# A change to a kernel

A Trainium2 kernel in raw Bass for eight cores. Each change is traced through the code before it is run; then its result is given, and at the end why.

## The inputs

From the reference program:

~~~python
kernel_name = 'mk_sandwich_d1_jaxref_1024_8fa582'
~~~

The reference program's inputs, by name, type and shape, before any split over the cores:

~~~text
L0_attn_x: float32 [8, 4096, 1024]
L0_ffn_slot_init: float32 [64, 1024]
L0_ffn_w1: float32 [2048, 512]
L0_ffn_b1: float32 [512]
L0_ffn_w2: float32 [512, 64]
L0_ffn_b2: float32 [64]
L0_ffn_tau: float32 [1]
L0_ffn_Wih: float32 [3072, 1024]
L0_ffn_Whh: float32 [3072, 1024]
L0_ffn_bih: float32 [3072]
L0_ffn_bhh: float32 [3072]
L0_ffn_wq: float32 [1024, 256]
L0_ffn_bq: float32 [256]
L0_ffn_wk: float32 [1024, 256]
L0_ffn_bk: float32 [256]
L0_ffn_wv: float32 [1024, 1024]
L0_ffn_bv: float32 [1024]
L0_ffn_ln_g: float32 [1024]
L0_ffn_ln_b: float32 [1024]
L0_ffn_wvp: float32 [1024, 1024]
L0_ffn_bvp: float32 [1024]
L0_ffn_wo: float32 [1024, 1024]
L0_ffn_bo: float32 [1024]
~~~

## The kernel

This version passes the check below. Parts that the changes do not touch are left out, as marked.

~~~python
import numpy as np
import ml_dtypes
import concourse.bass as bass
import concourse.mybir as mybir
from concourse.bass_utils import run_bass_kernel_spmd
from contextlib import ExitStack
F32 = mybir.dt.float32
BF16 = mybir.dt.bfloat16
AF = mybir.ActivationFunctionType
OP = mybir.AluOpType
AX = mybir.AxisListType.X
P = 128
NT = 32
NP = NT // 2
D = 1024
H = 512
NS = 64
DQ = 256
EPS = 1e-5
NCORES = 8
NX1 = 5
NPAIRED = 12
NX3 = 8
GC = 4
NW = 3
NSP = 4
NMID = 3
NCHUNK = 52
NG = NCHUNK // GC
ROWS = ("bhr", "bhz", "bhn", "bir", "biz", "bin", "bv", "bvp", "g", "b", "bo")
NROW = 2 * len(ROWS)
SELECT = {"r": ("bhr", "bir"), "z": ("bhz", "biz"), "hn": ("bhn",), "in": ("bin",), "bv": ("bv",),
          "bvp": ("bvp",), "g": ("g",), "b": ("b",), "bo0": 0, "bo1": 1}
NSEL = len(SELECT)
def _build():
    nc = bass.Bass("TRN2", target_bir_lowering=False, dynamic_dma_scratch_size=4096)
    def din(name, shp, dt=F32):
        return nc.dram_tensor(name, shp, dt, kind="ExternalInput").ap()
    x_d = din("x", [NT * P, D])
    out_d = nc.dram_tensor("out", [NT * P, D], F32, kind="ExternalOutput").ap()
# ... lines 41 to 50 left out
    x2_d = nc.dram_tensor("x2", [2 * NSP * P, D], F32, kind="Internal").ap()
# ... lines 52 to 60 left out
    def row(ap, n, parts):
        return ap.rearrange("(o j) -> o j", o=1).broadcast_to((parts, n))
    es = ExitStack()
    with es:
        sbt = lambda name, shp, dt=F32: es.enter_context(nc.sbuf_tensor(name, shp, dt))
        sem = lambda name: es.enter_context(nc.semaphore(name))
        sb_x = sbt("sb_x", [P, NT * D])
        cmat = sbt("cmat", [P, 4 * P], BF16)
        c_e2 = sbt("ce2", [P, NT])
        alpha = sbt("alpha", [P, NT * NS], BF16)
        gh = sbt("gh", [P, 3 * H])
        sT = sbt("sT", [P, 8 * NS], BF16)
        w2 = sbt("w2_s", [P, 4 * NS], BF16)
        b2b = sbt("b2b", [P, NS])
        mv = sbt("mv", [P, NT * 2])
        nm = sbt("nm", [P, NT])
        r1 = sbt("r1", [P, NT])
        sq = sbt("sqs", [P, NT])
        s2 = sq
        vr = sbt("vr", [P, NT])
        r3 = vr
        half = sbt("half", [P, 4])
        eps = sbt("eps", [P, 1])
        tmp = sbt("tmp", [P, 8])
        smT = sbt("smT", [P, 8], BF16)
        smf = sbt("smf", [P, 8])
        crow = sbt("crow", [P, H], BF16)
        brow = sbt("brow", [NS, H], BF16)
        csel = sbt("csel", [NS, NSEL * P], BF16)
        tau = sbt("tau_s", [P, 1])
        itau = sbt("itau", [P, 1])
        dnr = mv
        bn6 = sbt("bn6", [P, 24])
        bqk = sbt("bqk_s", [P, 4])
        wsl = sbt("wsl", [P, NW * GC * D], BF16)
        x1b = sbt("x1b", [P, NX1 * D], BF16)
        tri, upr, one, eye = (cmat[:, k * P:(k + 1) * P] for k in range(4))
        R0 = es.enter_context(nc.psum_tensor("R0", [P, D], F32))
        R1 = es.enter_context(nc.psum_tensor("R1", [P, D], F32))
        R2 = es.enter_context(nc.psum_tensor("R2", [P, D], F32))
        R3 = es.enter_context(nc.psum_tensor("R3", [P, D], F32))
        RR = [R0, R1, R2, R3]
        SI = R2[:, 0:H]
        XB = R2[:, H:D].bitcast(BF16)
        BA = R3[:, 0:H]
        BB = R3[:, H:D]
        SPARE = R0[:, H:D]
        DN = R1[:, 0:NS]
        ea = ExitStack()
        sba = lambda name, shp, dt=F32: ea.enter_context(nc.sbuf_tensor(name, shp, dt))
        w1a = sba("w1a_s", [P, 8 * H], BF16)
        junk = sba("junk", [P, D], BF16)
        xT = sba("xT", [P, 2 * 8 * 2 * P], BF16)
        htb = sba("htb", [P, 4 * 2 * P], BF16)
        x3b = sba("x3b_s", [P, NX3 * D], BF16)
        Lb = sba("Lb", [P, 2 * 4 * NS])
        db = sba("db", [P, 4 * NS])
        eb = db
        m8 = sba("m8", [P, 2 * 32])
        zb = sba("zb", [P, 4])
        rz = sba("rz", [P, 4])
        ea.close()
        w1b = x3b[:, 4 * D:4 * D + 8 * H]
        rowf = x3b[0:NS, 3 * D:4 * D].bitcast(F32)
        b1r = Lb[0:NS, 0:H]
        xtail = sb_x[:, 24 * D:32 * D].bitcast(BF16)
        whh_at = (xtail[:, 0:8 * D], xtail[:, 8 * D:16 * D], wsl[:])
        em = ExitStack()
        sbm = lambda name, shp, dt=F32: em.enter_context(nc.sbuf_tensor(name, shp, dt))
# ... lines 130 to 133 left out
        siT = sbm("siT", [P, H], BF16)
        svd = sbm("svd", [P, D], BF16)
        snb = svd[:, 0:H]
# ... lines 137 to 147 left out
        pr = gh[:, 0:H]
        pz = gh[:, H:D]
        hn = gh[:, D:D + H]
        yv = pr
        def xs(j):
            return sb_x[:, j * D:(j + 1) * D]
        def x1s(j):
            return x1b[:, (j % NX1) * D:(j % NX1 + 1) * D]
        def x3s(j):
            return x3b[:, (j % NX3) * D:(j % NX3 + 1) * D]
        def pair(p):
            return sb_x[:, 2 * p * D:2 * (p + 1) * D]
        def slot(g):
            if NW <= g < NW + NSP:
                return pair(g - NW).bitcast(BF16)
            ten, k = ((wsl, g) if g < NW else (x1b, 0) if g == 7 else (msl, g - 8) if g < 11 else (wsl, g - 11))
            return ten[:, k * GC * D:(k + 1) * GC * D]
        def wch(c):
            return slot(c // GC)[:, (c % GC) * D:(c % GC + 1) * D]
# ... lines 167 to 176 left out
        s_set, s_r1, s_s2, s_r3, s_x3 = (sem(n) for n in ("set", "r1", "s2", "r3", "x3"))
        s_x1 = [sem("x1even"), sem("x1odd")]
        s_bn, s_agg, s_var, s_x2, s_xT = (sem(n) for n in ("bn", "agg", "var", "x2", "xT"))
        s_log, s_top, s_dist, s_wgt, s_al = (sem(n) for n in ("log", "top", "dist", "wgt", "al"))
        s_smT, s_bhi, s_brow, s_itau, s_csum, s_crow = (
            sem(n) for n in ("smT", "bhi", "brow", "itau", "csum", "crow"))
        s_cum, s_tr, s_hA, s_hB, s_lg, s_si, s_gate, s_c0 = (
            sem(n) for n in ("cum", "tr", "hA", "hB", "lg", "si", "gate", "c0"))
        s_sqc, s_sqx, s_msq, s_var3, s_gA, s_gB, s_exp, s_gh = (
            sem(n) for n in ("sqc", "sqx", "msq", "var3", "gA", "gB", "exp", "gh"))
        (s_dn, s_pr, s_pz, s_pn, s_alT, s_snT0, s_qk, s_sc, s_pv, s_ebT0, s_sco, s_gb, s_psm, s_yT0, s_pvp, s_svT0,
         s_po) = (sem("m_" + n) for n in ("dn", "pr", "pz", "pn", "alT", "snT0", "qk", "sc", "pv", "ebT0", "sco",
                                          "gb", "psm", "yT0", "pvp", "svT0", "po"))
        (s_siT, s_ebd0, s_gates, s_snT, s_qk1, s_soft, s_norm, s_yT, s_svT, s_mean, s_svd0) = (
            sem("m_" + n) for n in ("siT", "ebd0", "gates", "snT", "qk1", "soft", "norm", "yT", "svT", "mean", "svd0"))
        (s_tr_r, s_tr_z, s_tr_n, s_aT, s_eb, s_vb, s_svb, s_svT1, s_svf, s_svd1, s_yrs) = (
            sem("m_" + n) for n in ("tanh_r", "tanh_z", "tanh_n", "aT", "eb", "vb", "svb", "svT1", "svf", "svd1",
                                    "yrs"))
        s_tp, s_tq, s_tv, s_ts, s_tf = (sem("t_" + n) for n in ("prod", "sqr", "var", "scale", "sum"))
        def group(j):
            return j // 2 if j < NPAIRED else NPAIRED // 2 + (j - NPAIRED) // 4
        def group_size(j):
            return (2 if j % 2 else 0) if j < NPAIRED else (4 if j % 4 == 3 else 0)
        def xin(j):
            return s_xin[j if j < 2 else j - j % 2]
        FIRST, LAST = -4, NP + 6
        SPILL_AT = {4: 0, 5: 1, 6: 2, 7: 3}
        LOAD_AT = {8: (2,), 10: (0, 1), 11: (3,), 12: (4,), 13: (5,), 14: (6,)}
        GATE_AT = {5: 0, 7: 1, 9: 2}
        turns = list(range(2 * NSP, NT)) + list(range(2 * NSP))
        def by4(ap):
            return ap.rearrange("p (t s) -> p t s", s=NS)
        def sp_program(s):
            def load_x(a, n):
                s.dma_start(out=sb_x[:, a * D:(a + n) * D].rearrange("p (j c) -> p j c", c=D),
                            in_=x_r[:, a:a + n, :]).then_inc(s_xin[a], 16)
# ... lines 213 to 222 left out
            for i in range(FIRST, LAST):
# ... lines 224 to 232 left out
                if i in GATE_AT and GATE_AT[i] < 2:
# ... lines 234 to 236 left out
                    load_x(26 + 4 * g, 2)
            s.wait_ge(s_al, NP // 2)
            s.wait_ge(s_si, NT)
            s.wait_ge(s_var3, NT)
            s.dma_start(out=c_ps[:], in_=cps_d).then_inc(s_ps, 16)
            for p in range(NSP):
                s.wait_ge(s_spill[p], 16)
                if p == 0:
                    s.wait_ge(s_pz, 2)
                elif p < 3:
                    s.wait_ge(s_pn, p)
                else:
                    s.wait_ge(s_qk, 1)
# ... lines 250 to 256 left out
        def pool_program(g):
            def load(name_sem, out, in_):
                g.dma_start(out=out, in_=in_).then_inc(name_sem, 16)
            def load_group(name_sem, out, in_):
                load(name_sem, out.rearrange("p (k c) -> p k c", c=D), in_.rearrange("k p c -> p k c"))
            def load_whh(n):
                for u in range(2):
                    load_group(s_whh[n][u], whh_at[n][:, u * GC * D:(u + 1) * GC * D], whh_d[n, u])
            def stats_pow(j):
                n = group_size(j)
                if n:
                    a = j - n + 1
                    g.wait_ge(s_var, group(j) + 1)
                    g.tensor_tensor(r1[:, a:j + 1], r1[:, a:j + 1], half[:, 0:n], op=OP.pow).then_inc(s_r1, 1)
            def make_x1(j):
                if not 0 <= j < NT:
                    return
                if j % (2 if j < NPAIRED else 4) == 0:
                    g.wait_ge(s_r1, group(j) + 1)
                if j >= NX1:
                    g.wait_ge(s_cum, j - NX1 + 3)
                g.tensor_scalar(x1s(j), xs(j), nm[:, j:j + 1], r1[:, j:j + 1],
                                op0=OP.add, op1=OP.mult).then_inc(s_x1[j % 2], 1)
            def scale2(j):
                if not 0 <= j < NT:
                    return
                g.wait_ge(s_msq, j + 1)
                g.tensor_tensor(s2[:, j:j + 1], s2[:, j:j + 1], half[:, 0:1], op=OP.pow).then_inc(s_s2, 1)
            def make_x3(j):
                if not 0 <= j < NT:
                    return
                g.wait_ge(s_var3, j + 1)
                g.tensor_tensor(r3[:, j:j + 1], r3[:, j:j + 1], half[:, 0:1], op=OP.pow).then_inc(s_r3, 1)
                g.wait_ge(s_r3, j + 1)
                if j == 3:
                    g.wait_ge(s_brow, 2)
                if j == 4:
                    g.wait_ge(s_c0, 1)
                if j >= NX3:
                    g.wait_ge(s_si, j - NX3 + 1)
                g.tensor_scalar(x3s(j), xs(j), nm[:, j:j + 1], r3[:, j:j + 1],
                                op0=OP.add, op1=OP.mult).then_inc(s_x3, 1)
            load(s_st, sT[:], st_d)
            g.memset(rowf, 0.0).then_inc(s_set, 1)
            g.memset(half[:], -0.5).then_inc(s_set, 1)
            g.memset(eps[:], EPS).then_inc(s_set, 1)
            g.memset(crow[:], 0.0).then_inc(s_set, 1)
            g.memset(brow[:], 0.0).then_inc(s_set, 1)
            g.wait_ge(s_xin[1], 16)
            load_group(s_w1a, w1a[:], w1a_d)
            load_group(s_w1b, w1b, w1b_d)
            load(s_w2, w2[:], w2_d)
            load_whh(0)
            g.wait_ge(s_set, 5)
            for i in range(FIRST, LAST):
                if i == 0:
                    load_whh(1)
                if i == 2:
                    load_whh(2)
                for n in LOAD_AT.get(i, ()):
                    p = n - NW
                    if p >= 0:
                        g.wait_ge(s_spill[p], 16)
                        g.wait_ge(s_var3, 2 * p + 2)
                        g.wait_ge(s_x3, 2 * p + 2)
                    elif n < 2:
                        g.wait_ge(s_gate, 3)
                    load_group(s_wm[n], slot(n), wmid_d[n])
                if i == NP:
                    g.wait_ge(s_cum, NT)
                    load_group(s_wm[7], slot(7), wmid_d[7])
                make_x1(2 * i + 1)
# ... lines 329 to 355 left out
        def dve_program(v):
            def stats(j):
                b = bn6[:, (j % 2) * 12:(j % 2) * 12 + 12]
                v.wait_ge(xin(j), 16)
                v.bn_stats(b[:, 0:6], sb_x[:, j * D:j * D + H])
                v.bn_stats(b[:, 6:12], sb_x[:, j * D + H:(j + 1) * D]).then_inc(s_bn, 1)
                v.wait_ge(s_bn, j + 1)
                v.bn_aggr(mv[:, 2 * j:2 * j + 2], b).then_inc(s_agg, 1)
                n = group_size(j)
                if n:
                    a = j - n + 1
                    mvp = mv[:, 2 * a:2 * j + 2].rearrange("p (t k) -> p t k", k=2)
                    v.wait_ge(s_agg, j + 1)
                    v.tensor_scalar(nm[:, a:j + 1], mvp[:, :, 0], -1.0, None, op0=OP.mult)
                    v.tensor_scalar(r1[:, a:j + 1], mvp[:, :, 1], EPS, None, op0=OP.add).then_inc(s_var, 1)
            def make_x2(j):
                if not 0 <= j < NT:
                    return
                v.wait_ge(s_s2, j + 1)
                v.scalar_tensor_tensor(xs(j), RR[j % 2][:], s2[:, j:j + 1], xs(j),
                                       op0=OP.mult, op1=OP.add).then_inc(s_x2, 1)
            def evac_t(j):
                if not 0 <= j < NT:
                    return
                v.wait_ge(s_tr, j + 1)
                v.tensor_copy(xTv[:, j // 2 % 2, :, j % 2, :],
                              XB.rearrange("p (c k) -> p c k", k=P)).then_inc(s_xT, 1)
            def lg(k):
                return Lb[:, (k % 2) * 4 * NS:(k % 2 + 1) * 4 * NS]
            def m8g(k, r):
                m = m8[:, (k % 2) * 32:(k % 2 + 1) * 32].rearrange("p (t k) -> p t k", k=8)
                return m[:, :, r:r + 1].broadcast_to((P, 4, NS))
            def top(i):
                if not 0 <= i < NP:
                    return
                k, o = i // 2, (i % 2) * 2 * NS
                lo = lg(k)[:, o:o + 2 * NS]
                v.wait_ge(s_lg, i + 1)
                if i == 0:
                    v.wait_ge(s_b2, 16)
                v.tensor_tensor(by4(lo), by4(BA[:, 0:2 * NS]), b2b[:].unsqueeze(1).broadcast_to((P, 2, NS)),
                                op=OP.add).then_inc(s_log, 1)
                v.wait_ge(s_log, i + 1)
                for t2 in range(2):
                    q = (k % 2) * 32 + (i % 2) * 16 + 8 * t2
                    v.max(out=m8[:, q:q + 8], in_=lo[:, t2 * NS:(t2 + 1) * NS]).then_inc(s_top, 1)
            def shift(i):
                if not (0 <= i < NP and i % 2):
                    return
                k = i // 2
                v.wait_ge(s_top, 4 * k + 4)
                v.tensor_tensor(by4(db[:]), by4(lg(k)), m8g(k, 0), op=OP.subtract).then_inc(s_dist, 1)
            def weigh(i):
                if not (0 <= i < NP and i % 2):
                    return
                k = i // 2
                v.tensor_tensor(by4(lg(k)), by4(lg(k)), m8g(k, 7), op=OP.is_ge).then_inc(s_wgt, 1)
                v.wait_ge(s_exp, k + 1)
                v.wait_ge(s_wgt, 4 * k + 1)
                v.tensor_tensor(eb[:], eb[:], lg(k), op=OP.mult).then_inc(s_wgt, 1)
                v.wait_ge(s_wgt, 4 * k + 2)
                v.tensor_reduce(zb[:], by4(eb[:]), axis=AX, op=OP.add).then_inc(s_wgt, 1)
                v.wait_ge(s_wgt, 4 * k + 3)
                v.reciprocal(rz[:], zb[:]).then_inc(s_wgt, 1)
                v.wait_ge(s_wgt, 4 * k + 4)
                v.tensor_tensor(by4(alpha[:, 4 * k * NS:4 * (k + 1) * NS]), by4(eb[:]),
                                rz[:].unsqueeze(2).broadcast_to((P, 4, NS)), op=OP.mult).then_inc(s_al, 1)
            def slot_mean():
                v.wait_ge(s_st, 16)
                v.tensor_reduce(smf[:], by4(sT[:]), axis=AX, op=OP.add).then_inc(s_smT, 1)
                v.wait_ge(s_smT, 1)
                v.tensor_scalar(smT[:], smf[:], 1.0 / NS, None, op0=OP.mult).then_inc(s_smT, 1)
            def bias_rows():
                v.wait_ge(s_set, 5)
                v.wait_ge(s_rows[0], 16)
                v.wait_ge(s_rows[1], 16)
                v.tensor_copy(brow[0:32, :], rowf[0:32, :]).then_inc(s_brow, 1)
                v.tensor_copy(htb[32:64, H:D], rowf[32:64, :]).then_inc(s_bhi, 1)
                v.wait_ge(s_bhi, 1)
                v.tensor_tensor(brow[32:64, :], rowf[32:64, :], htb[32:64, H:D],
                                op=OP.subtract).then_inc(s_brow, 1)
            def tau_row():
                v.wait_ge(s_tau, 16)
                v.tensor_reduce(tmp[:, 0:1], tau[:], axis=AX, op=OP.max,
                                apply_absolute_value=True).then_inc(s_itau, 1)
                v.wait_ge(s_itau, 1)
                v.tensor_scalar(tmp[:, 1:2], tmp[:, 0:1], 0.1, None, op0=OP.add).then_inc(s_itau, 1)
                v.wait_ge(s_itau, 2)
                v.reciprocal(itau[:], tmp[:, 1:2]).then_inc(s_itau, 1)
            def const_row():
                v.wait_ge(s_c0, 1)
                v.wait_ge(s_b1, 16)
                v.tensor_tensor(b1r, SI[0:NS, :], b1r, op=OP.add).then_inc(s_csum, 1)
                v.wait_ge(s_csum, 1)
                v.tensor_copy(crow[0:1, :], b1r[0:1, :]).then_inc(s_crow, 1)
                v.tensor_copy(htb[32:33, 0:H], b1r[32:33, :]).then_inc(s_csum, 1)
                v.wait_ge(s_csum, 2)
                v.tensor_tensor(crow[32:33, :], b1r[32:33, :], htb[32:33, 0:H],
                                op=OP.subtract).then_inc(s_crow, 1)
            for i in range(FIRST, LAST):
# ... lines 456 to 466 left out
                evac_t(2 * i - 3)
                make_x2(2 * i)
                top(i - 3)
                shift(i - 3)
                if i == 4:
                    stats(13)
                if i > 4 and 2 * i + 7 < NT:
# ... lines 474 to 480 left out
                evac_t(2 * i - 2)
                make_x2(2 * i + 1)
            v.wait_ge(s_dn, 2)
            v.tensor_scalar(dnr[:], DN, 1e-8, None, op0=OP.add).then_inc(s_siT, 1)
            v.wait_ge(s_siT, 1)
            v.reciprocal(dnr[:], dnr[:]).then_inc(s_siT, 1)
            v.wait_ge(s_siT, 2)
            v.wait_ge(s_si, NT)
            v.wait_ge(s_var3, NT)
            v.tensor_tensor(siT[:].rearrange("p (c s) -> p c s", s=NS), SI.rearrange("p (c s) -> p c s", s=NS),
                            dnr[:].unsqueeze(1).broadcast_to((P, 8, NS)), op=OP.mult).then_inc(s_siT, 1)
            v.memset(ebd[:], 0.0).then_inc(s_ebd0, 1)
            v.wait_ge(s_pr, 2)
            v.wait_ge(s_gh, 3)
            v.tensor_tensor(pr, BA, pr, op=OP.add).then_inc(s_gates, 1)
            v.wait_ge(s_tr_r, 1)
            v.scalar_tensor_tensor(hn, pr, 1.0, hn, op0=OP.add, op1=OP.mult).then_inc(s_gates, 1)
            v.wait_ge(s_pz, 2)
            v.tensor_tensor(pz, BB, pz, op=OP.add).then_inc(s_gates, 1)
            v.wait_ge(s_pn, 2)
            v.wait_ge(s_gates, 2)
            v.scalar_tensor_tensor(hn, hn, 0.5, R0[:, 0:H], op0=OP.mult, op1=OP.add).then_inc(s_gates, 1)
            v.wait_ge(s_tr_z, 1)
            v.tensor_scalar(pr, pz, -0.5, 0.5, op0=OP.mult, op1=OP.add).then_inc(s_gates, 1)
            v.wait_ge(s_spk, 16)
            v.scalar_tensor_tensor(spk, pz, 1.0, spk, op0=OP.add, op1=OP.mult).then_inc(s_gates, 1)
            v.wait_ge(s_tr_n, 1)
            v.wait_ge(s_gates, 5)
            v.tensor_tensor(hn, hn, pr, op=OP.mult).then_inc(s_gates, 1)
            v.wait_ge(s_gates, 7)
            v.scalar_tensor_tensor(snb, spk, 0.5, hn, op0=OP.mult, op1=OP.add).then_inc(s_gates, 1)
            v.wait_ge(s_gates, 8)
            v.scalar_tensor_tensor(hn, spk, 0.5, hn, op0=OP.mult, op1=OP.add).then_inc(s_gates, 1)
            def turned(dst, dup=1):
                xv = XB[:, 0:4 * P].rearrange("p (k h s) -> p k h s", h=2, s=NS)
                return dst.rearrange("p (h k u s) -> p k h u s", h=2, k=4, u=dup)[:, :, :, 0, :], xv
            v.wait_ge(s_snT0, 1)
            v.tensor_copy(*turned(snT)).then_inc(s_snT, 1)
            v.wait_ge(s_qk, 1)
            v.wait_ge(s_bqk, 16)
            for k in range(2):
# ... lines 522 to 568 left out
            for u, j in enumerate(turns):
# ... lines 570 to 572 left out
                v.scalar_tensor_tensor(xs(j), RR[u % 4][:], s2[:, j:j + 1], xs(j),
                                       op0=OP.mult, op1=OP.add).then_inc(s_tf, 1)
        def act_program(a):
            def load(name_sem, out, in_):
                a.dma_start(out=out, in_=in_).then_inc(name_sem, 16)
            def sq_c(j):
                if not 0 <= j < NT:
                    return
                a.wait_ge(s_cum, j + 1)
                a.activation(junk[:], RR[j % 2][:], AF.Square, scale=1.0 / 32.0,
                             accum_out=sq[:, j:j + 1]).then_inc(s_sqc, 1)
                if j == 0:
                    a.wait_ge(s_e2, 16)
                a.wait_ge(s_sqc, j + 1)
                a.activation(s2[:, j:j + 1], sq[:, j:j + 1], AF.Identity, bias=c_e2[:, j:j + 1]).then_inc(s_msq, 1)
            def sq_x(j):
                if not 0 <= j < NT:
                    return
                a.wait_ge(s_x2, j + 1)
                a.activation(junk[:], xs(j), AF.Square, bias=nm[:, j:j + 1],
                             accum_out=vr[:, j:j + 1]).then_inc(s_sqx, 1)
                if j == 0:
                    a.wait_ge(s_set, 3)
                a.wait_ge(s_sqx, j + 1)
                a.activation(r3[:, j:j + 1], vr[:, j:j + 1], AF.Identity, scale=1.0 / D,
                             bias=eps[:]).then_inc(s_var3, 1)
            def gelu_a(i):
                if 0 <= i < NP:
                    a.wait_ge(s_hA, i + 1)
                    a.activation(htb[:, 0:H], BA, AF.Gelu).then_inc(s_gA, 1)
            def gelu_b(i):
                if 0 <= i < NP:
                    a.wait_ge(s_hB, i + 1)
                    a.activation(htb[:, H:D], BB, AF.Gelu).then_inc(s_gB, 1)
            def exps(i):
                if not (0 <= i < NP and i % 2):
                    return
                k = i // 2
                a.preload_act_table(AF.Exp)
                if k == 0:
                    a.wait_ge(s_itau, 3)
                a.wait_ge(s_dist, k + 1)
                a.activation(eb[:], db[:], AF.Exp, scale=itau[:]).then_inc(s_exp, 1)
                if k < NT // 4 - 1:
                    a.preload_act_table(AF.Gelu)
            load(s_cmat, cmat[:], cmat_d)
            load(s_e2, c_e2[:], ce2_d)
            a.wait_ge(s_set, 1)
            for k, o in enumerate((0, 32)):
                load(s_rows[k], rowf[o:o + NROW, :], rows_d)
# ... lines 623 to 649 left out
            def keep_alpha_t(q):
                a.wait_ge(s_alT, q + 1)
                a.activation(aT[:, 4 * q * P:4 * (q + 1) * P], SPARE.bitcast(BF16)[:, 0:4 * P],
                             AF.Identity).then_inc(s_aT, 1)
# ... lines 654 to 681 left out
        def pe_program(e):
            def cumsum(j):
                if not 0 <= j < NT:
                    return
                R = RR[j % 2]
                if j >= 2:
                    e.wait_ge(s_x2, j - 1)
                    for h in range(2):
                        e.matmul(R[:, h * H:(h + 1) * H], upr, x1s(j - 2)[:, h * H:(h + 1) * H],
                                 start=False, stop=False, skip_group_check=True)
                if j >= 1:
                    for h in range(2):
                        e.matmul(R[:, h * H:(h + 1) * H], one, x1s(j - 1)[:, h * H:(h + 1) * H],
                                 start=(j == 1), stop=False, skip_group_check=True)
                else:
                    e.wait_ge(s_cmat, 16)
                e.wait_ge(s_x1[j % 2], j // 2 + 1)
                e.matmul(R[:, 0:H], tri, x1s(j)[:, 0:H], start=(j == 0), stop=True, skip_group_check=True)
                e.matmul(R[:, H:D], tri, x1s(j)[:, H:D], start=(j == 0), stop=True,
                         skip_group_check=True).then_inc(s_cum, 1)
            def trans(j):
                if not 0 <= j < NT:
                    return
                e.wait_ge(s_x3, j + 1)
                if j % 2:
                    e.wait_ge(s_xT, j)
                for dc in range(8):
                    t = e.transpose(XB[:, dc * P:(dc + 1) * P], x3s(j)[:, dc * P:(dc + 1) * P], eye)
                t.then_inc(s_tr, 1)
            def hidden(i, bank, jcs):
                for q, jc in enumerate(jcs):
                    ob = bank[:, q * 2 * P:(q + 1) * 2 * P]
                    for dc in range(8):
                        e.matmul(ob, w1a[:, dc * H + jc * P:dc * H + (jc + 1) * P],
                                 xT[:, (8 * (i % 2) + dc) * 2 * P:(8 * (i % 2) + dc + 1) * 2 * P],
                                 start=(q == 0 and dc == 0), stop=False, skip_group_check=True)
                    if i == 0 and q == 0:
                        e.wait_ge(s_crow, 2)
                    t = e.matmul(ob, crow[:, jc * P:(jc + 1) * P], one.unsqueeze(1).broadcast_to((P, 2, P)),
                                 start=False, stop=True, skip_group_check=True)
                return t
            def hidden_a(i):
                if not 0 <= i < NP:
                    return
                if i >= 1:
                    e.wait_ge(s_log, i)
                hidden(i, BA, (0, 1)).then_inc(s_hA, 1)
            def hidden_b(i):
                if not 0 <= i < NP:
                    return
                e.wait_ge(s_xT, 2 * i + 2)
                if i == 0:
                    e.wait_ge(s_w1a, 16)
                if i + 2 in GATE_AT:
                    e.wait_ge(s_gh, GATE_AT[i + 2] + 1)
                hidden(i, BB, (2, 3)).then_inc(s_hB, 1)
            def logits(i):
                if not 0 <= i < NP:
                    return
                e.wait_ge(s_gA, i + 1)
                if i == 0:
                    e.wait_ge(s_w2, 16)
                for t2 in range(2):
                    for jc in range(4):
                        t = e.matmul(BA[:, t2 * NS:(t2 + 1) * NS],
                                     htb[:, jc * 2 * P + t2 * P:jc * 2 * P + (t2 + 1) * P],
                                     w2[:, jc * NS:(jc + 1) * NS], start=(t2 == 0 and jc == 0), stop=(jc == 3),
                                     skip_group_check=True)
                t.then_inc(s_lg, 1)
            def slot_in(j):
                if not 0 <= j < NT:
                    return
                if j % 4 == 0:
                    e.wait_ge(s_al, j // 4 + 1)
                for dc in range(8):
                    t = e.matmul(SI[:, dc * NS:(dc + 1) * NS], x3s(j)[:, dc * P:(dc + 1) * P],
                                 alpha[:, j * NS:(j + 1) * NS], start=(j == 0 and dc == 0),
                                 stop=(j == NT - 1), skip_group_check=True)
                t.then_inc(s_si, 1)
            def add_rows(out, what, first=True):
                k = list(SELECT).index(what)
                return e.matmul(out, csel[:, k * P:(k + 1) * P], brow[:], start=first, stop=False,
                                skip_group_check=True)
            def gate_h(g):
                e.wait_ge(s_gB, g * 2 + 3)
                if g == 0:
                    e.wait_ge(s_sel, 16)
# ... lines 769 to 778 left out
            def const_sum():
                e.wait_ge(s_w1b, 16)
                e.wait_ge(s_smT, 2)
                for dc in range(8):
                    t = e.matmul(SI[0:NS, :], smT[:, dc:dc + 1].broadcast_to((P, NS)), w1b[:, dc * H:(dc + 1) * H],
                                 start=(dc == 0), stop=(dc == 7))
                t.then_inc(s_c0, 1)
            def busy(n, bank):
                for _ in range(n):
                    e.matmul(bank, one, cmat[:], start=True, stop=True, skip_group_check=True)
            def weight_sum(tiles):
                for j in tiles:
                    t = e.matmul(DN, one, alpha[:, j * NS:(j + 1) * NS], start=(j == 0), stop=(j == NT - 1),
                                 skip_group_check=True)
                t.then_inc(s_dn, 1)
            for i in range(FIRST, LAST):
                if i == 2:
                    const_sum()
                if i == NP + 2:
                    e.wait_ge(s_x2, NT)
                    e.wait_ge(s_al, 7)
                    weight_sum(range(0, NT - 4))
                if i == NP + 3:
# ... lines 802 to 805 left out
                if i == NP + 3:
                    e.wait_ge(s_al, 8)
                    weight_sum(range(NT - 4, NT))
                slot_in(2 * i - 10)
                cumsum(2 * i + 1)
                logits(i - 3)
                slot_in(2 * i - 9)
                hidden_b(i - 2)
                trans(2 * i - 2)
                cumsum(2 * i + 2)
                hidden_a(i - 2)
            busy(8, SPARE)
            def proj(bank, lhs, c0, done, first=False):
                for dc in range(8):
                    if dc % GC == 0:
                        e.wait_ge(s_wm[(c0 + dc) // GC], 16)
                    for h in range(2):
                        t = e.matmul(bank[h * NS:(h + 1) * NS, :], lhs[:, dc * NS:(dc + 1) * NS],
                                     wch(c0 + dc)[:, h * H:(h + 1) * H], start=(first and dc == 0),
                                     stop=(dc == 7), skip_group_check=True)
                    if dc % GC == GC - 1:
                        t.then_inc(done, 1)
            def alpha_t(q):
                if q:
                    e.wait_ge(s_aT, q)
                for k in range(4):
                    t = e.transpose(SPARE.bitcast(BF16)[:, k * P:(k + 1) * P],
                                    alpha[:, (4 * q + k) * P:(4 * q + k + 1) * P], eye)
                t.then_inc(s_alT, 1)
            def turn(src, done):
                for k in range(4):
                    t = e.transpose(XB[:, k * P:(k + 1) * P], src[:, k * P:(k + 1) * P], eye)
                t.then_inc(done, 1)
            e.wait_ge(s_siT, 3)
            proj(BA, siT, 0, s_pr, True)
            proj(BB, siT, 8, s_pz, True)
            add_rows(R0[:, 0:H], "in")
            proj(R0[:, 0:H], siT, 16, s_pn)
# ... lines 844 to 906 left out
            for u, j in enumerate(turns):
                R = RR[u % 4]
# ... lines 909 to 917 left out
        def _(s):
            sp_program(s)
        @blk.gpsimd
        def _(g):
            pool_program(g)
        @blk.vector
        def _(v):
            dve_program(v)
        @blk.scalar
        def _(a):
            act_program(a)
        @blk.tensor
        def _(e):
            pe_program(e)
    return nc
def _consts():
    tri = np.triu(np.ones((P, P)))
    cm = np.concatenate([tri, np.ones((P, P)) - tri, np.ones((P, P)), np.eye(P)], axis=1)
    t = np.arange(NT * P, dtype=np.float64).reshape(NT, P).T
    e2 = (EPS * (t + 1.0) ** 2).astype(np.float32)
    k = np.arange(P) % NS
    ps = (0.5 * (k[:, None] == k[None, :])).astype(np.float32)
    sel = np.zeros((NS, NSEL, P))
# ... lines 941 to 950 left out
def _chunks(w):
    return np.ascontiguousarray(w.reshape(8, P, w.shape[1]))
# ... lines 953 to 957 left out
    cm, e2, ps, sel = _consts()
# ... lines 959 to 983 left out
~~~

## The check

Each version is built for the chip and then run in the instruction-level simulator with its race detector on. The run must end, and the outputs must be finite and agree with the reference within bounds. A version can fail by a data race, a semaphore race, a deadlock, NaN or inf, wrong values, a read of memory that it has not written, or a refusal by the build. The simulator fills memory that was never written with NaN and refuses most reads of bytes that still belong to an earlier tile. The race detector takes semaphore waits and drains, with what follows from them, as order. Queue order serves between TensorE's matmuls and transposes, except in the row-tile case below; on another engine it does not order a compute instruction's write after an earlier compute instruction's read, whatever the distance. It also counts as data races, when nothing orders them, two engines on one PSUM bank and 32-partition quadrant, reads included; two matmuls from different row tiles of one tiling mode into one bank and quadrant; and two Pool instructions in which different Q7 cores both read or both write the same 16 partitions, the cores being counted from each operand's start partition. A wait on an engine's compute instruction covers its earlier compute instructions. Most reads of SBUF or PSUM bytes last written under another tensor's name are refused, padding included.

## Change 1, to the kernel above

~~~diff
--- before.py
+++ after.py
@@ -17,6 +17,7 @@
 NS = 64
 DQ = 256
 EPS = 1e-5
+ROOT_EPS = EPS ** 0.5
 NCORES = 8
 NX1 = 5
 NPAIRED = 12
@@ -80,7 +81,7 @@
         vr = sbt("vr", [P, NT])
         r3 = vr
         half = sbt("half", [P, 4])
-        eps = sbt("eps", [P, 1])
+        nb = sbt("nb", [P, NT])
         tmp = sbt("tmp", [P, 8])
         smT = sbt("smT", [P, 8], BF16)
         smf = sbt("smf", [P, 8])
@@ -89,7 +90,7 @@
         csel = sbt("csel", [NS, NSEL * P], BF16)
         tau = sbt("tau_s", [P, 1])
         itau = sbt("itau", [P, 1])
-        dnr = mv
+        dnr = mv[:, 0:1]
         bn6 = sbt("bn6", [P, 24])
         bqk = sbt("bqk_s", [P, 4])
         wsl = sbt("wsl", [P, NW * GC * D], BF16)
@@ -105,7 +106,7 @@
         BA = R3[:, 0:H]
         BB = R3[:, H:D]
         SPARE = R0[:, H:D]
-        DN = R1[:, 0:NS]
+        DN = R1[:, 0:1]
         ea = ExitStack()
         sba = lambda name, shp, dt=F32: ea.enter_context(nc.sbuf_tensor(name, shp, dt))
         w1a = sba("w1a_s", [P, 8 * H], BF16)
@@ -113,16 +114,16 @@
         xT = sba("xT", [P, 2 * 8 * 2 * P], BF16)
         htb = sba("htb", [P, 4 * 2 * P], BF16)
         x3b = sba("x3b_s", [P, NX3 * D], BF16)
-        Lb = sba("Lb", [P, 2 * 4 * NS])
         db = sba("db", [P, 4 * NS])
         eb = db
-        m8 = sba("m8", [P, 2 * 32])
+        low = sba("low", [P, 2 * NS])
+        m8 = sba("m8", [P, 16])
         zb = sba("zb", [P, 4])
         rz = sba("rz", [P, 4])
         ea.close()
         w1b = x3b[:, 4 * D:4 * D + 8 * H]
         rowf = x3b[0:NS, 3 * D:4 * D].bitcast(F32)
-        b1r = Lb[0:NS, 0:H]
+        b1r = xT[0:NS, 8 * 2 * P:12 * 2 * P].bitcast(F32)
         xtail = sb_x[:, 24 * D:32 * D].bitcast(BF16)
         whh_at = (xtail[:, 0:8 * D], xtail[:, 8 * D:16 * D], wsl[:])
         em = ExitStack()
@@ -177,15 +178,15 @@
         s_set, s_r1, s_s2, s_r3, s_x3 = (sem(n) for n in ("set", "r1", "s2", "r3", "x3"))
         s_x1 = [sem("x1even"), sem("x1odd")]
         s_bn, s_agg, s_var, s_x2, s_xT = (sem(n) for n in ("bn", "agg", "var", "x2", "xT"))
-        s_log, s_top, s_dist, s_wgt, s_al = (sem(n) for n in ("log", "top", "dist", "wgt", "al"))
+        s_log, s_top, s_low, s_dist, s_wgt, s_al = (sem(n) for n in ("log", "top", "low", "dist", "wgt", "al"))
         s_smT, s_bhi, s_brow, s_itau, s_csum, s_crow = (
             sem(n) for n in ("smT", "bhi", "brow", "itau", "csum", "crow"))
         s_cum, s_tr, s_hA, s_hB, s_lg, s_si, s_gate, s_c0 = (
             sem(n) for n in ("cum", "tr", "hA", "hB", "lg", "si", "gate", "c0"))
-        s_sqc, s_sqx, s_msq, s_var3, s_gA, s_gB, s_exp, s_gh = (
-            sem(n) for n in ("sqc", "sqx", "msq", "var3", "gA", "gB", "exp", "gh"))
-        (s_dn, s_pr, s_pz, s_pn, s_alT, s_snT0, s_qk, s_sc, s_pv, s_ebT0, s_sco, s_gb, s_psm, s_yT0, s_pvp, s_svT0,
-         s_po) = (sem("m_" + n) for n in ("dn", "pr", "pz", "pn", "alT", "snT0", "qk", "sc", "pv", "ebT0", "sco",
+        s_sqc, s_sqx, s_gA, s_gB, s_exp, s_gh = (
+            sem(n) for n in ("sqc", "sqx", "gA", "gB", "exp", "gh"))
+        (s_dn, s_siT0, s_pr, s_pz, s_pn, s_alT, s_snT0, s_qk, s_sc, s_pv, s_ebT0, s_sco, s_gb, s_psm, s_yT0, s_pvp, s_svT0,
+         s_po) = (sem("m_" + n) for n in ("dn", "siT0", "pr", "pz", "pn", "alT", "snT0", "qk", "sc", "pv", "ebT0", "sco",
                                           "gb", "psm", "yT0", "pvp", "svT0", "po"))
         (s_siT, s_ebd0, s_gates, s_snT, s_qk1, s_soft, s_norm, s_yT, s_svT, s_mean, s_svd0) = (
             sem("m_" + n) for n in ("siT", "ebd0", "gates", "snT", "qk1", "soft", "norm", "yT", "svT", "mean", "svd0"))
@@ -237,7 +238,7 @@
                     load_x(26 + 4 * g, 2)
             s.wait_ge(s_al, NP // 2)
             s.wait_ge(s_si, NT)
-            s.wait_ge(s_var3, NT)
+            s.wait_ge(s_sqx, NT)
             s.dma_start(out=c_ps[:], in_=cps_d).then_inc(s_ps, 16)
             for p in range(NSP):
                 s.wait_ge(s_spill[p], 16)
@@ -280,12 +281,12 @@
             def scale2(j):
                 if not 0 <= j < NT:
                     return
-                g.wait_ge(s_msq, j + 1)
+                g.wait_ge(s_sqc, j + 1)
                 g.tensor_tensor(s2[:, j:j + 1], s2[:, j:j + 1], half[:, 0:1], op=OP.pow).then_inc(s_s2, 1)
             def make_x3(j):
                 if not 0 <= j < NT:
                     return
-                g.wait_ge(s_var3, j + 1)
+                g.wait_ge(s_sqx, j + 1)
                 g.tensor_tensor(r3[:, j:j + 1], r3[:, j:j + 1], half[:, 0:1], op=OP.pow).then_inc(s_r3, 1)
                 g.wait_ge(s_r3, j + 1)
                 if j == 3:
@@ -299,7 +300,6 @@
             load(s_st, sT[:], st_d)
             g.memset(rowf, 0.0).then_inc(s_set, 1)
             g.memset(half[:], -0.5).then_inc(s_set, 1)
-            g.memset(eps[:], EPS).then_inc(s_set, 1)
             g.memset(crow[:], 0.0).then_inc(s_set, 1)
             g.memset(brow[:], 0.0).then_inc(s_set, 1)
             g.wait_ge(s_xin[1], 16)
@@ -307,7 +307,7 @@
             load_group(s_w1b, w1b, w1b_d)
             load(s_w2, w2[:], w2_d)
             load_whh(0)
-            g.wait_ge(s_set, 5)
+            g.wait_ge(s_set, 4)
             for i in range(FIRST, LAST):
                 if i == 0:
                     load_whh(1)
@@ -317,7 +317,7 @@
                     p = n - NW
                     if p >= 0:
                         g.wait_ge(s_spill[p], 16)
-                        g.wait_ge(s_var3, 2 * p + 2)
+                        g.wait_ge(s_sqx, 2 * p + 2)
                         g.wait_ge(s_x3, 2 * p + 2)
                     elif n < 2:
                         g.wait_ge(s_gate, 3)
@@ -367,6 +367,8 @@
                     mvp = mv[:, 2 * a:2 * j + 2].rearrange("p (t k) -> p t k", k=2)
                     v.wait_ge(s_agg, j + 1)
                     v.tensor_scalar(nm[:, a:j + 1], mvp[:, :, 0], -1.0, None, op0=OP.mult)
+                    v.tensor_scalar(nb[:, a:j + 1], mvp[:, :, 0], -1.0 / 32.0, ROOT_EPS / 32.0,
+                                    op0=OP.mult, op1=OP.add)
                     v.tensor_scalar(r1[:, a:j + 1], mvp[:, :, 1], EPS, None, op0=OP.add).then_inc(s_var, 1)
             def make_x2(j):
                 if not 0 <= j < NT:
@@ -380,44 +382,37 @@
                 v.wait_ge(s_tr, j + 1)
                 v.tensor_copy(xTv[:, j // 2 % 2, :, j % 2, :],
                               XB.rearrange("p (c k) -> p c k", k=P)).then_inc(s_xT, 1)
-            def lg(k):
-                return Lb[:, (k % 2) * 4 * NS:(k % 2 + 1) * 4 * NS]
-            def m8g(k, r):
-                m = m8[:, (k % 2) * 32:(k % 2 + 1) * 32].rearrange("p (t k) -> p t k", k=8)
-                return m[:, :, r:r + 1].broadcast_to((P, 4, NS))
             def top(i):
                 if not 0 <= i < NP:
                     return
-                k, o = i // 2, (i % 2) * 2 * NS
-                lo = lg(k)[:, o:o + 2 * NS]
+                lg = BA[:, 0:2 * NS]
+                o = (i % 2) * 2 * NS
                 v.wait_ge(s_lg, i + 1)
                 if i == 0:
                     v.wait_ge(s_b2, 16)
-                v.tensor_tensor(by4(lo), by4(BA[:, 0:2 * NS]), b2b[:].unsqueeze(1).broadcast_to((P, 2, NS)),
+                v.tensor_tensor(by4(lg), by4(lg), b2b[:].unsqueeze(1).broadcast_to((P, 2, NS)),
                                 op=OP.add).then_inc(s_log, 1)
                 v.wait_ge(s_log, i + 1)
                 for t2 in range(2):
-                    q = (k % 2) * 32 + (i % 2) * 16 + 8 * t2
-                    v.max(out=m8[:, q:q + 8], in_=lo[:, t2 * NS:(t2 + 1) * NS]).then_inc(s_top, 1)
-            def shift(i):
-                if not (0 <= i < NP and i % 2):
-                    return
-                k = i // 2
-                v.wait_ge(s_top, 4 * k + 4)
-                v.tensor_tensor(by4(db[:]), by4(lg(k)), m8g(k, 0), op=OP.subtract).then_inc(s_dist, 1)
+                    v.max(out=m8[:, 8 * t2:8 * t2 + 8], in_=lg[:, t2 * NS:(t2 + 1) * NS]).then_inc(s_top, 1)
+                for t2 in range(2):
+                    v.wait_ge(s_top, 2 * i + t2 + 1)
+                    v.tensor_scalar(low[:, t2 * NS:(t2 + 1) * NS], lg[:, t2 * NS:(t2 + 1) * NS],
+                                    m8[:, 8 * t2 + 7:8 * t2 + 8], -1e30, op0=OP.is_lt, op1=OP.mult).then_inc(s_low, 1)
+                for t2 in range(2):
+                    v.wait_ge(s_low, 2 * i + t2 + 1)
+                    v.scalar_tensor_tensor(db[:, o + t2 * NS:o + (t2 + 1) * NS], lg[:, t2 * NS:(t2 + 1) * NS],
+                                           m8[:, 8 * t2:8 * t2 + 1], low[:, t2 * NS:(t2 + 1) * NS],
+                                           op0=OP.subtract, op1=OP.add).then_inc(s_dist, 1)
             def weigh(i):
                 if not (0 <= i < NP and i % 2):
                     return
                 k = i // 2
-                v.tensor_tensor(by4(lg(k)), by4(lg(k)), m8g(k, 7), op=OP.is_ge).then_inc(s_wgt, 1)
                 v.wait_ge(s_exp, k + 1)
-                v.wait_ge(s_wgt, 4 * k + 1)
-                v.tensor_tensor(eb[:], eb[:], lg(k), op=OP.mult).then_inc(s_wgt, 1)
-                v.wait_ge(s_wgt, 4 * k + 2)
                 v.tensor_reduce(zb[:], by4(eb[:]), axis=AX, op=OP.add).then_inc(s_wgt, 1)
-                v.wait_ge(s_wgt, 4 * k + 3)
+                v.wait_ge(s_wgt, 2 * k + 1)
                 v.reciprocal(rz[:], zb[:]).then_inc(s_wgt, 1)
-                v.wait_ge(s_wgt, 4 * k + 4)
+                v.wait_ge(s_wgt, 2 * k + 2)
                 v.tensor_tensor(by4(alpha[:, 4 * k * NS:4 * (k + 1) * NS]), by4(eb[:]),
                                 rz[:].unsqueeze(2).broadcast_to((P, 4, NS)), op=OP.mult).then_inc(s_al, 1)
             def slot_mean():
@@ -426,7 +421,7 @@
                 v.wait_ge(s_smT, 1)
                 v.tensor_scalar(smT[:], smf[:], 1.0 / NS, None, op0=OP.mult).then_inc(s_smT, 1)
             def bias_rows():
-                v.wait_ge(s_set, 5)
+                v.wait_ge(s_set, 4)
                 v.wait_ge(s_rows[0], 16)
                 v.wait_ge(s_rows[1], 16)
                 v.tensor_copy(brow[0:32, :], rowf[0:32, :]).then_inc(s_brow, 1)
@@ -467,7 +462,6 @@
                 evac_t(2 * i - 3)
                 make_x2(2 * i)
                 top(i - 3)
-                shift(i - 3)
                 if i == 4:
                     stats(13)
                 if i > 4 and 2 * i + 7 < NT:
@@ -481,15 +475,19 @@
                 evac_t(2 * i - 2)
                 make_x2(2 * i + 1)
             v.wait_ge(s_dn, 2)
-            v.tensor_scalar(dnr[:], DN, 1e-8, None, op0=OP.add).then_inc(s_siT, 1)
+            v.tensor_scalar(dnr, DN, 1e-8, None, op0=OP.add).then_inc(s_siT, 1)
             v.wait_ge(s_siT, 1)
-            v.reciprocal(dnr[:], dnr[:]).then_inc(s_siT, 1)
+            v.reciprocal(dnr, dnr).then_inc(s_siT, 1)
             v.wait_ge(s_siT, 2)
             v.wait_ge(s_si, NT)
-            v.wait_ge(s_var3, NT)
-            v.tensor_tensor(siT[:].rearrange("p (c s) -> p c s", s=NS), SI.rearrange("p (c s) -> p c s", s=NS),
-                            dnr[:].unsqueeze(1).broadcast_to((P, 8, NS)), op=OP.mult).then_inc(s_siT, 1)
+            v.wait_ge(s_sqx, NT)
+            v.tensor_scalar(snb, SI, dnr, None, op0=OP.mult).then_inc(s_siT, 1)
+            def turned(dst, dup=1):
+                xv = XB[:, 0:4 * P].rearrange("p (k h s) -> p k h s", h=2, s=NS)
+                return dst.rearrange("p (h k u s) -> p k h u s", h=2, k=4, u=dup)[:, :, :, 0, :], xv
             v.memset(ebd[:], 0.0).then_inc(s_ebd0, 1)
+            v.wait_ge(s_siT0, 1)
+            v.tensor_copy(*turned(siT[:])).then_inc(s_siT, 1)
             v.wait_ge(s_pr, 2)
             v.wait_ge(s_gh, 3)
             v.tensor_tensor(pr, BA, pr, op=OP.add).then_inc(s_gates, 1)
@@ -511,9 +509,6 @@
             v.scalar_tensor_tensor(snb, spk, 0.5, hn, op0=OP.mult, op1=OP.add).then_inc(s_gates, 1)
             v.wait_ge(s_gates, 8)
             v.scalar_tensor_tensor(hn, spk, 0.5, hn, op0=OP.mult, op1=OP.add).then_inc(s_gates, 1)
-            def turned(dst, dup=1):
-                xv = XB[:, 0:4 * P].rearrange("p (k h s) -> p k h s", h=2, s=NS)
-                return dst.rearrange("p (h k u s) -> p k h u s", h=2, k=4, u=dup)[:, :, :, 0, :], xv
             v.wait_ge(s_snT0, 1)
             v.tensor_copy(*turned(snT)).then_inc(s_snT, 1)
             v.wait_ge(s_qk, 1)
@@ -578,24 +573,17 @@
             def sq_c(j):
                 if not 0 <= j < NT:
                     return
-                a.wait_ge(s_cum, j + 1)
-                a.activation(junk[:], RR[j % 2][:], AF.Square, scale=1.0 / 32.0,
-                             accum_out=sq[:, j:j + 1]).then_inc(s_sqc, 1)
                 if j == 0:
                     a.wait_ge(s_e2, 16)
-                a.wait_ge(s_sqc, j + 1)
-                a.activation(s2[:, j:j + 1], sq[:, j:j + 1], AF.Identity, bias=c_e2[:, j:j + 1]).then_inc(s_msq, 1)
+                a.wait_ge(s_cum, j + 1)
+                a.activation(junk[:], RR[j % 2][:], AF.Square, scale=1.0 / 32.0, bias=c_e2[:, j:j + 1],
+                             accum_out=sq[:, j:j + 1]).then_inc(s_sqc, 1)
             def sq_x(j):
                 if not 0 <= j < NT:
                     return
                 a.wait_ge(s_x2, j + 1)
-                a.activation(junk[:], xs(j), AF.Square, bias=nm[:, j:j + 1],
+                a.activation(junk[:], xs(j), AF.Square, scale=1.0 / 32.0, bias=nb[:, j:j + 1],
                              accum_out=vr[:, j:j + 1]).then_inc(s_sqx, 1)
-                if j == 0:
-                    a.wait_ge(s_set, 3)
-                a.wait_ge(s_sqx, j + 1)
-                a.activation(r3[:, j:j + 1], vr[:, j:j + 1], AF.Identity, scale=1.0 / D,
-                             bias=eps[:]).then_inc(s_var3, 1)
             def gelu_a(i):
                 if 0 <= i < NP:
                     a.wait_ge(s_hA, i + 1)
@@ -611,7 +599,7 @@
                 a.preload_act_table(AF.Exp)
                 if k == 0:
                     a.wait_ge(s_itau, 3)
-                a.wait_ge(s_dist, k + 1)
+                a.wait_ge(s_dist, 4 * k + 4)
                 a.activation(eb[:], db[:], AF.Exp, scale=itau[:]).then_inc(s_exp, 1)
                 if k < NT // 4 - 1:
                     a.preload_act_table(AF.Gelu)
@@ -724,7 +712,7 @@
                 if not 0 <= i < NP:
                     return
                 if i >= 1:
-                    e.wait_ge(s_log, i)
+                    e.wait_ge(s_dist, 2 * i)
                 hidden(i, BA, (0, 1)).then_inc(s_hA, 1)
             def hidden_b(i):
                 if not 0 <= i < NP:
@@ -753,10 +741,10 @@
                     return
                 if j % 4 == 0:
                     e.wait_ge(s_al, j // 4 + 1)
-                for dc in range(8):
-                    t = e.matmul(SI[:, dc * NS:(dc + 1) * NS], x3s(j)[:, dc * P:(dc + 1) * P],
-                                 alpha[:, j * NS:(j + 1) * NS], start=(j == 0 and dc == 0),
-                                 stop=(j == NT - 1), skip_group_check=True)
+                for h in range(2):
+                    t = e.matmul(SI[h * NS:(h + 1) * NS, :], alpha[:, j * NS:(j + 1) * NS],
+                                 x3s(j)[:, h * H:(h + 1) * H], start=(j == 0), stop=(j == NT - 1),
+                                 skip_group_check=True)
                 t.then_inc(s_si, 1)
             def add_rows(out, what, first=True):
                 k = list(SELECT).index(what)
@@ -788,8 +776,8 @@
                     e.matmul(bank, one, cmat[:], start=True, stop=True, skip_group_check=True)
             def weight_sum(tiles):
                 for j in tiles:
-                    t = e.matmul(DN, one, alpha[:, j * NS:(j + 1) * NS], start=(j == 0), stop=(j == NT - 1),
-                                 skip_group_check=True)
+                    t = e.matmul(DN, alpha[:, j * NS:(j + 1) * NS].unsqueeze(1).broadcast_to((P, 2, NS)), one[:, 0:1],
+                                 start=(j == 0), stop=(j == NT - 1), skip_group_check=True)
                 t.then_inc(s_dn, 1)
             for i in range(FIRST, LAST):
                 if i == 2:
@@ -806,9 +794,9 @@
                 if i == NP + 3:
                     e.wait_ge(s_al, 8)
                     weight_sum(range(NT - 4, NT))
-                slot_in(2 * i - 10)
                 cumsum(2 * i + 1)
                 logits(i - 3)
+                slot_in(2 * i - 10)
                 slot_in(2 * i - 9)
                 hidden_b(i - 2)
                 trans(2 * i - 2)
@@ -837,6 +825,8 @@
                     t = e.transpose(XB[:, k * P:(k + 1) * P], src[:, k * P:(k + 1) * P], eye)
                 t.then_inc(done, 1)
             e.wait_ge(s_siT, 3)
+            turn(snb, s_siT0)
+            e.wait_ge(s_siT, 4)
             proj(BA, siT, 0, s_pr, True)
             proj(BB, siT, 8, s_pz, True)
             add_rows(R0[:, 0:H], "in")
@@ -934,7 +924,7 @@
     tri = np.triu(np.ones((P, P)))
     cm = np.concatenate([tri, np.ones((P, P)) - tri, np.ones((P, P)), np.eye(P)], axis=1)
     t = np.arange(NT * P, dtype=np.float64).reshape(NT, P).T
-    e2 = (EPS * (t + 1.0) ** 2).astype(np.float32)
+    e2 = (EPS ** 0.5 * (t + 1.0) / 32.0).astype(np.float32)
     k = np.arange(P) % NS
     ps = (0.5 * (k[:, None] == k[None, :])).astype(np.float32)
     sel = np.zeros((NS, NSEL, P))
~~~

### Trace

1. Hunks in order.
- `ROOT_EPS` is added; `eps` goes and `nb` [P, 32] comes.
- `dnr` becomes `mv[:, 0:1]` and `DN` becomes `R1[:, 0:1]`.
- `Lb` goes, `low` comes, and `m8` shrinks to 16 columns. `b1r` moves into the second half of `xT`.
- Semaphores: `s_low` and `s_siT0` are added; `s_msq` and `s_var3` go. Waits move to `s_sqc`/`s_sqx`, and `s_set` counts to 4.
- `stats` writes `nb`. `top` works in PSUM on `BA` and writes `db`; `shift` goes and `weigh` has two `s_wgt` steps.
- The tail scales `SI` into `snb`, transposes through `XB` and copies into `siT`.
- `sq_c`/`sq_x` fold epsilon into the Square bias.
- `hidden_a` waits `s_dist`; `slot_in` swaps operands and moves after `logits`; `weight_sum` gives [128, 1]; `e2` changes.

2. Values of the folded epsilon. `sq_c` now sums (R/32 + sqrt(eps)(t+1)/32)^2 over 1024 columns. That is mean(R^2) + eps(t+1)^2 + 2 sqrt(eps)(t+1) mean(R). R is a prefix sum of mean-subtracted rows, so mean(R) is near 0 apart from bf16 rounding. `sq_x` has bias (sqrt(eps) - mean)/32, giving variance + eps, because adding `R*s2` leaves the row mean almost unchanged. The values hold.

3. Is `nb` written before ACT reads it? DVE writes it just before the `r1` write that raises `s_var`. `sq_x(j)` waits `s_x2` at j+1, raised by a later DVE instruction that covers `nb`. `c_e2` is guarded by `a.wait_ge(s_e2, 16)`, now ahead of the first Square.

4. `s_set` has four memsets: rowf, half, crow, brow. The Pool and DVE waits are for 4, and ACT's wait for 1 means rowf. The removed wait for 3 served only `eps`. Printed counts agree.

5. `b1r` = `xT[0:64, 2048:3072]` as fp32 is [64, 512], the old shape. Can `evac_t(2)`, the first writer of that half, land before `const_row` finishes? `evac_t(2)` waits `s_tr` 3. On PE, `trans(2)` at i=2 follows `hidden_b(0)`, which contains `e.wait_ge(s_crow, 2)`. The last `const_row` instruction raises that count, so its reads are over. The load that fills `b1r` is left out.

6. `top(0)`: `s_lg` 1, add in place in `BA[:, 0:128]`, `s_log` 1, two max (`s_top` 1, 2), two `low` (`s_low` 1, 2), two `db` (`s_dist` 1, 2). `top(1)` fills `db[:, 128:256]` and reaches `s_dist` 4; `exps` for k=0 waits 4k+4 = 4. For `top(15)` the count is 32, and k=7 waits 32. Each instruction has at most one PSUM tensor, the PSUM write is fp32, and the scalars are fp32 [P, 1]. Values below the eighth get about -1e30, so Exp gives 0; the others keep their distance.

7. PE against DVE on the `BA` bank: `hidden_a(i)` waits `s_dist` 2i, the end of `top(i-1)`, which covers the earlier reads. `logits(i)` follows `gelu_a(i)` through `s_gA`. These engines do not meet there.

8. `db` is single and now written one trip earlier. `top(2)` writes `db[:, 0:128]`; is `weigh(1)` ahead of it on DVE? In the passing code `slot_in(0)` stood before `logits(2)` at i=5 and waited `s_al` 1, while `top(2)` waited for `logits(2)`; a `weigh(1)` placed after `top(2)` would have hung. So it is ahead. `logits` now precedes `slot_in`, which removes the PE path from `s_al`. The order is supplied by `v.wait_ge(s_log, i + 1)`: that DVE instruction comes after the alpha multiply, and its wait covers that read. The same wait protects `m8` and `low`. In `weigh`, the 2k+1 and 2k+2 waits protect `zb` and `rz`.

9. `slot_in`: alpha [128, 64] stationary and x3 [128, 512] moving give [64, 512] at partitions 0 and 64, two column tiles of one row tile, separate quadrants. Each starts at j=0, so neither clears the other; the Trainium skill's PSUM page puts the clear at bank and written quadrants. Can the later position starve the x3 ring? `trans(2i-2)` needs `slot_in(2i-10)`, still earlier on PE. A cycle would need Pool to place `make_x3(2i-2)` before `make_x1(2i+1)`; that pool_program order is partly left out.

10. `weight_sum`: 2 x 64 stationary columns with a zero step and one moving column give [128, 1]; row h*64+s is the sum for slot s. `s_x2` at 32 precedes the start in R1. The scale multiplies `SI` row h*64+s by the matching reciprocal.

11. Transpose: `XB` column k*128 + h*64 + s holds feature h*512 + k*128 + c. `turned` puts it at chunk h*4+k, which is what `proj` reads. `s_siT` runs 1, 2, 3 (`snb`), 4 (`siT`); PE waits 3, turns, then waits 4. DVE waits `s_siT0` before copying, so the later `snb` write also follows the PE read.

12. Overlay and space: `nb` adds 128 bytes against 4 for `eps`, while the first overlay loses 1728. The second overlay's total is left out, so no sum can be formed. Printed tail writes follow `s_si` 32 and `s_sqx` 32, which cover the first overlay's users.

13. `junk`: the dropped ACT self-waits also separated successive Square writes to it. `sq_x(j)` follows `sq_c(j)` through `s_s2` and `s_x2`. A following `sq_c` is ordered after `sq_x(j)` only if its `s_cum` implies `trans(j)`, roughly from tile j+4 on. The act_program order is left out. These are writes only, never read, on one engine whose queue the Trainium skill calls strict FIFO; the check's text names a write after a read, not this pair. This remains a doubt, without a demonstrated failure.

14. No certain fault stands. The riskiest new access is the early write of `db` in `top`, closed by `v.wait_ge(s_log, i + 1)`. Remaining doubts are the repeated `junk` write (B) and unseen Pool order (D). The forecast is a pass.

Verdict before the run: it passes the check (chance of passing: 66 in 100).

### Result

The version was refused by the build.

~~~text
AssertionError: matmul: the stationary operand (lhsT) lowers to [[2048, 128], [0, 2], [1, 64]], which must be a [K, M] pattern with exactly one free dimension (got 3 dims including the partition dim); slice or rearrange lhsT so its free dims merge (the compiler back end: "RHS AP can only have one free dimension")
  line 919, in _build: @blk.tensor
  line 921, in _: pe_program(e)
  line 788, in pe_program: weight_sum(range(0, NT - 4))
  line 779, in weight_sum: t = e.matmul(DN, alpha[:, j * NS:(j + 1) * NS].unsqueeze(1).broadcast_to((P, 2, NS)), one[:, 0:1],
~~~

## Trying a fix

The build refuses the stationary operand of the matmul in `weight_sum`, called with `range(0, NT - 4)`. In `[[2048, 128], [0, 2], [1, 64]]`, 2048 is the row of `alpha`, NT*NS = 32*64, and 128 the partitions; `[0, 2]` comes from `unsqueeze(1).broadcast_to((P, 2, NS))` and `[1, 64]` from the NS slots. A step of 0 followed by 64 unit steps cannot merge into one free dimension, while lhsT must be [K, M]. Change 1 set this off by making `alpha` stationary and duplicating it there. The repair has to put each slot's sum at rows s and 64+s with a stationary operand that has one free dimension. Two matmuls into the halves of `DN` do so, as `slot_in` does for `SI`, without another buffer. The other printed stationary operands have one free dimension, including the single-column broadcast in `const_sum`.

~~~diff
--- before.py
+++ after.py
@@ -777,6 +777,7 @@
             def weight_sum(tiles):
                 for j in tiles:
-                    t = e.matmul(DN, alpha[:, j * NS:(j + 1) * NS].unsqueeze(1).broadcast_to((P, 2, NS)), one[:, 0:1],
-                                 start=(j == 0), stop=(j == NT - 1), skip_group_check=True)
+                    for h in range(2):
+                        t = e.matmul(DN[h * NS:(h + 1) * NS, :], alpha[:, j * NS:(j + 1) * NS], one[:, 0:1],
+                                     start=(j == 0), stop=(j == NT - 1), skip_group_check=True)
                 t.then_inc(s_dn, 1)
             for i in range(FIRST, LAST):
~~~

Each stationary operand is now a [128, 64] slice with one free dimension. The halves of `DN` occupy separate quadrants, so the start at j=0 for h=1 leaves the first half's bits alone, and both share one row tile. `t` is the last matmul, so `s_dn` still rises once per call and reaches 2. What weighs against a pass is whatever the build refusal hid: repeated `junk` writes, left-out orders, and numerics. Chance of passing: 77 in 100.

The patched version failed with a data race.

~~~text
RaceCondition: Single-core race (core 0)
WRITE(junk) without proper synchronization with prior op WRITE(junk) which is Activation instruction #9, but this WRITE is only synchronized with Activation instructions through #0.
Prior Instruction I-1433 : ACT Activation out=[dt.bfloat16@junk_set:[[1024, 128], [1, 1024]], dt.float32@sqs_set:[[32, 128], [1, 1]]] in=[dt.float32@R0_set:[[1024, 128], [1, 1024]], dt.float32@ce2_set:[[32, 128], [1, 1]], 0.03125, 0] func=ActivationFunctionType.Square  update:S[sqc]++1
Current Instruction I-1435 : ACT Activation out=[dt.bfloat16@junk_set:[[1024, 128], [1, 1024]], dt.float32@sqs_set+1:[[32, 128], [1, 1]]] in=[dt.float32@R1_set:[[1024, 128], [1, 1024]], dt.float32@ce2_set+1:[[32, 128], [1, 1]], 0.03125, 0] func=ActivationFunctionType.Square  update:S[sqc]++1
~~~

### A second try, on top of the first

The build now completes, so the stationary operand's fault is gone; the race that it hid shows. I-1433 is `sq_c(0)`, with `R0_set` and `ce2_set`; I-1435 is `sq_c(1)`, with `R1_set`, `ce2_set+1` and `sqs_set+1`. Both write all 1024 columns of `junk`. The first is Activation instruction #9, while the second is ordered only after instructions through #0: its `s_cum` wait says nothing of the earlier Square, and ACT's queue does not order the two writes for the detector. Change 1 dropped `a.wait_ge(s_sqc, j + 1)` along with the Identity step, and likewise `a.wait_ge(s_sqx, j + 1)`. A repair has to supply completion of each Square before the next write of the same bytes of `junk`. Putting both waits directly behind their Squares covers any interleaving, including left-out calls; the epsilon folding stays.

~~~diff
--- before.py
+++ after.py
@@ -579,4 +579,5 @@
                 a.activation(junk[:], RR[j % 2][:], AF.Square, scale=1.0 / 32.0, bias=c_e2[:, j:j + 1],
                              accum_out=sq[:, j:j + 1]).then_inc(s_sqc, 1)
+                a.wait_ge(s_sqc, j + 1)
             def sq_x(j):
                 if not 0 <= j < NT:
@@ -585,4 +586,5 @@
                 a.activation(junk[:], xs(j), AF.Square, scale=1.0 / 32.0, bias=nb[:, j:j + 1],
                              accum_out=vr[:, j:j + 1]).then_inc(s_sqx, 1)
+                a.wait_ge(s_sqx, j + 1)
             def gelu_a(i):
                 if 0 <= i < NP:
~~~

Each Square raises its own count to j+1 just before ACT waits for it, so no later Square can write `junk` unordered, and the waits cannot deadlock. No count or byte of space changes. In the tail, Pool's wait on `s_sqx` covers the overlaid `junk`. What remains is a fault beyond this early race: the in-place work in `BA`, the new transpose, left-out orders or the numerical bounds. Chance of passing: 80 in 100.

The patched version passed the check.

The run confirms the two patches together, in the check alone; the version was not run on a chip. The self-waits cure the race by real order and keep the Identity steps out. They give up ACT's freedom to start its next instruction before a Square completes; a wait in front of the next Square was another place. Neither wait was tested alone. That they cover left-out writers of `junk` was a guess.

## Why change 1 failed

The rule that decides the build case is the assertion's: lhsT must be a [K, M] pattern with exactly one free dimension, and a repeat in front of a run does not merge with it. Before the change, `one` was stationary, a plain 128-column slice, and alpha was the moving operand.

The second rule is the detector's: two writes by ACT to the same bytes need an order made by waits or a drain, directly or through other engines, even when nothing reads the bytes. ACT's waits on its own Squares, there to feed the Identity steps, had supplied it.

On a chip. The build refuses this version, so no program exists and nothing reaches a chip.

The trace in hindsight. Step 10 went wrong: "2 x 64 stationary columns with a zero step and one moving column give [128, 1]". It followed the arithmetic and took the pattern's legality for granted. The printed code offered a contrast. `hidden` passes `one.unsqueeze(1).broadcast_to((P, 2, P))` in the moving place, while the printed stationary operands of the kernel before the change have one free dimension, even the zero-step one in `const_sum`.

Step 13 found the second fault and named the dropped self-waits, but set it aside as "a doubt, without a demonstrated failure". It leaned on the strict FIFO queue and on the check's text naming a write after a read. The check takes waits and drains as order, and queue order serves between TensorE's matmuls and transposes, except in the row-tile case, so two ACT writes that no wait or drain orders, directly or through another engine, should have counted as a fault. The pair that raced was the first two `sq_c` calls; no left-out line was needed to see that `cumsum(1)` waits for no Square.

Step 14's "No certain fault stands" inherits both errors, and it ranked the early write of `db` above the `junk` pair. The recounts in step 6 (`s_dist` 32 after `top(15)`) and step 12 (1728 bytes) hold. The patched version passed with the `db` write and the new transpose as the change wrote them.

To carry over. When a change moves a tensor from the moving to the stationary side of a matmul, write out the new lhsT as step and count pairs and check that exactly one free dimension remains. A repeat placed before a run of columns leaves two. When a change drops an engine's wait on its own instruction, list every buffer that the instruction writes, scratch included, and find what now orders the next write.
